# A change to a kernel

A Trainium2 kernel in raw Bass. Each change is traced through the code before it is run; then its result is given, and at the end why.

## The inputs

From the reference program:

~~~python
kernel_name = 'mk_vit_tower_d1_tok_img1024_r4_1e1252'
~~~

The reference program's inputs, by name, type and shape:

~~~text
x: float32 [8, 3, 256, 256]
L0_tok_scharr: float32 [2, 1, 3, 3]
L0_attn_norm1_w: float32 [256]
L0_attn_norm1_b: float32 [256]
L0_attn_norm2_w: float32 [256]
L0_attn_norm2_b: float32 [256]
L0_attn_wq: float32 [256, 256]
L0_attn_wk: float32 [256, 256]
L0_attn_wv: float32 [256, 256]
L0_attn_wo: float32 [256, 256]
L0_attn_w1: float32 [1024, 256]
L0_attn_b1: float32 [1024]
L0_attn_w2: float32 [256, 1024]
L0_attn_b2: float32 [256]
L0_attn_ls1: float32 [256]
L0_attn_ls2: float32 [256]
L0_ffn_gate_w: float32 [16, 256]
L0_ffn_w1: float32 [16, 128, 256]
L0_ffn_w3: float32 [16, 128, 256]
L0_ffn_w2: float32 [16, 256, 128]
L0_ffn_sw1: float32 [128, 256]
L0_ffn_sw3: float32 [128, 256]
L0_ffn_sw2: float32 [256, 128]
~~~

## The kernel

This version passes the check below. Parts that the changes do not touch are left out, as marked.

~~~python
from contextlib import ExitStack
import numpy as np
import concourse.bass as bass
from concourse import mybir
F32 = mybir.dt.float32
F32R = mybir.dt.float32r
I32 = mybir.dt.int32
BF16 = mybir.dt.bfloat16
ALU = mybir.AluOpType
ACT = mybir.ActivationFunctionType
AX = mybir.AxisListType
P = 128
NIMG, NCH, D = 8, 3, 256
T = 256
NT = T // P
KC = D // P
TILES = NIMG * NT
HEADS, HD = 16, 16
# ... lines 19 to 26 left out
NBLK = NIMG * T // BLK
BT = BLK // P
GRAY = (0.2989, 0.587, 0.114)
EPS = 1e-5
ROOT_BITS = float(0x5F3759DF)
MASKED = -1e30
NG = 4
# ... lines 34 to 46 stand in the diff
def build(nc, x, shift, scharr_rows, scharr, ident, ident16, mask0, mask1, rope_cos_t, rope_sin_t,
          wqkT, wvT, woT, ls1_rows, n1w, n1b, n2w, n2b, w1T, b1, w2T, b2_rows, ls2_rows,
          gateT, e13T, e2T, out):
    with ExitStack() as ctx:
        def sb(name, shape, dt=F32, until=ctx):
            return until.enter_context(nc.sbuf_tensor(name, shape, dt))
        def ps(name, shape):
            return ctx.enter_context(nc.psum_tensor(name, shape, F32))
        sem = {n: ctx.enter_context(nc.semaphore(n)) for n in STAGES}
# ... lines 56 to 59 left out
        wo = sb("wo", [P, KC, D])
        ls1 = sb("ls1", [P, D])
        ls2 = sb("ls2", [P, D])
        b2 = sb("b2", [P, D])
        norm_wb = sb("norm_wb", [P, 4, KC])
        w1 = sb("w1", [P, KC, FFN])
        b1c = sb("b1c", [P, FC])
        w2 = sb("w2", [P, FC, D])
        gate = sb("gate", [P, KC, EXPERTS])
        Hb = sb("Hb", [P, TILES, D])
        XT = sb("XT", [P, KC, NIMG * T], F32R)
        XTlow = sb("XTlow", [P, KC, NIMG * T], F32R)
        stats3 = sb("stats3", [P, 2, NT, 6])
        mv3 = sb("mv3", [P, 2, NT, 2])
        vars3 = sb("vars3", [P, 1, NT])
        root3 = sb("root3", [P, 3, 1, NT])
        with ExitStack() as phase:
            xin = sb("xin", [P, 2, NCH, NT, D], until=phase)
            gray = sb("gray", [P, 2, NT, D + 2], until=phase)
            halo = sb("halo", [3, 2, NT, D], until=phase)
            edge = sb("edge", [P, 2, NT, D], until=phase)
            xhat = sb("xhat", [P, NT, D], until=phase)
            hT = sb("hT", [P, KC, T], until=phase)
# ... lines 83 to 90 left out
            wqk = sb("wqk", [P, KC, 2 * D], until=phase)
            wv = sb("wv", [P, KC, D], until=phase)
# ... lines 93 to 95 left out
            QKT = sb("QKT", [P, 2, 2, PAIRS, T], F32R, phase)
# ... lines 97 to 100 left out
            AO = sb("AO", [P, 2, NT, D], until=phase)
            x1 = sb("x1", [P, 2, NT, D], until=phase)
            x2 = sb("x2", [P, NT, D], until=phase)
            aoT = sb("aoT", [P, KC, T], until=phase)
            wos = sb("wos", [P, NT, D], until=phase)
            xhat2 = sb("xhat2", [P, NT, D], until=phase)
            h2 = sb("h2", [P, KC, T], until=phase)
# ... lines 108 to 112 left out
            root2 = sb("root2", [P, 3, 1, NT], until=phase)
        w13 = sb("w13", [P, 2, KC, 2 * HID])
        we2 = sb("we2", [P, 2, D])
        w1high = sb("w1high", [P, KC, FFN], F32R)
        w1low = sb("w1low", [P, KC, FFN], F32R)
        w2high = sb("w2high", [P, FC, D], F32R)
        w2low = sb("w2low", [P, FC, D], F32R)
# ... lines 120 to 126 stand in the diff
        gatelow = sb("gatelow", [P, KC, EXPERTS], F32R)
        logitsT = sb("logitsT", [EXPERTS, BLK])
        gmax = sb("gmax", [P, BT])
        gsh = sb("gsh", [P, BT, EXPERTS])
        gexp = sb("gexp", [P, BT, EXPERTS + TOPK])
        top8 = sb("top8", [P, BT, 8])
        keys = sb("keys", [P, BT, 8])
# ... lines 134 to 138 left out
        w13high = sb("w13high", [P, 2, KC, 2 * HID], F32R)
        w13low = sb("w13low", [P, 2, KC, 2 * HID], F32R)
        we2high = sb("we2high", [P, 2, D], F32R)
        we2low = sb("we2low", [P, 2, D], F32R)
# ... lines 143 to 152 left out
        def wait_apart(eng, signal, value, carrier):
            eng.wait_ge(signal, value)
            if not isinstance(value, int):
                eng.sem_inc(carrier, 1)
# ... lines 157 to 161 left out
        later_constants = (
            (wo[:], woT), (ls1[:], ls1_rows), (norm_wb[:, 2], n2w), (norm_wb[:, 3], n2b),
            (w1[:], w1T), (b1c[:], b1), (w2[:], w2T), (b2[:], b2_rows), (ls2[:], ls2_rows), (gate[:], gateT))
        def at(n, count):
            return slice(n, n + count) if isinstance(n, int) else bass.ds(n, count)
        xv = x.rearrange("i c (t p) d -> p i c t d", p=P)
        ov = out.rearrange("i (t p) d -> p (i t) d", p=P)
        x_loaded = (sem["x_loaded0"], sem["x_loaded1"])
        halo_loaded = (sem["halo_loaded0"], sem["halo_loaded1"])
        w_loaded = (sem["w_loaded0"], sem["w_loaded1"])
# ... lines 172 to 178 stand in the diff
        @block.sync
        def _(sp):
            def load_x(i, u):
                w(sp, sem["gray_ready"], i - 1)
                for c in range(NCH):
                    sp.dma_start(xin[:, u, c], xv[:, at(i, 1), c].rearrange("p i t d -> p (i t) d")
                                 ).then_inc(x_loaded[u], 16)
            def load_halo(m, u):
                sp.wait_ge(sem["gray_ready"], m + 1)
                for t in range(NT):
                    row = gray[(0, P - 1)[t]:(1, P)[t], u, 1 - t, :]
                    shifts = bass.AP(tensor=row.tensor, offset=row.offset, ap=[row.ap[0], [1, 3], [1, D]])
# ... lines 191 to 205 left out
            for dst, src in later_constants:
                sp.dma_start(dst, src).then_inc(sem["const_b"], 16)
            def load_expert(e, u):
                w(sp, sem["we_low"], 2 * (e - 1))
                sp.dma_start(w13[:, u], e13T[:, at(e, 1)].rearrange("p e c h -> p (e c) h")).then_inc(w_loaded[u], 16)
                sp.dma_start(we2[:, u], e2T[:, at(e, 1)].rearrange("p e d -> p (e d)")).then_inc(w_loaded[u], 16)
            load_halo(1, 1)
            with sp.Fori(1, NIMG // 2) as j:
# ... lines 214 to 222 left out
            for b in range(NBLK):
                sp.wait_ge(sem["acc_ready"], CREDIT_ACC + BT * (NBLK * EXPERTS + b + 1))
                sp.dma_start(ov[:, BT * b:BT * b + BT], Hb[:, BT * b:BT * b + BT]).then_inc(sem["out_stored"], 16)
            sp.wait_ge(sem["out_stored"], 16 * NBLK)
        @block.gpsimd
        def _(pool):
            pool.sem_inc(sem["h2T_low"], CREDIT_LOW)
            pool.sem_inc(sem["base_ready"], CREDIT_LOW)
            pool.memset(halo_band[:], 0.0).then_inc(sem["memset_done"], 1)
            pool.memset(gray[:], 0.0).then_inc(sem["memset_done"], 1)
            pool.wait_ge(sem["memset_done"], 2)
            def make_gray(i, u):
                w(pool, sem["conv_done"], 2 * (i - 1))
                wait_apart(pool, x_loaded[u], 8 * NCH * (i - u) + 16 * NCH, sem["pool_carrier"])
# ... lines 237 to 245 stand in the diff
                w(pool, sem["rope_low"], 4 * (m - 1) + 2 * t + 2)
                pool.tensor_tensor(qkr[:, t], rcos[:, t], rsin[:, t], ALU.add).then_inc(sem["rope_ready"], 1)
            def rope_low(m, t):
                for qk, (high, low) in enumerate(((slice(0, 4, 2), slice(1, 4, 2)), (slice(0, 2), slice(2, 4)))):
                    pool.wait_ge(sem["rope_high"], 4 * m + 2 * t + qk + 1)
                    pool.tensor_tensor(qks[:, t, qk, :, low], qkr[:, t, qk].unsqueeze(2).broadcast_to([P, HEADS, 2, HD]),
                                       qks[:, t, qk, :, high].bitcast(F32), ALU.subtract).then_inc(sem["rope_low"], 1)
            def residual(l, u):
                pool.wait_ge(sem["wo_scaled"], l + 1)
                pool.wait_ge(sem["base_ready"], CREDIT_LOW + l)
# ... lines 256 to 262 stand in the diff
                pool.tensor_tensor(XTlow[:, :, at_l], h2[:], XT[:, :, at_l].bitcast(F32), ALU.subtract
                                   ).then_inc(sem["h2T_low"], 1)
            def step(i, u, front, tail, gray_next):
                if gray_next:
                    make_gray(i + 2, u)
                if tail:
                    residual(i - 1, 1 - u)
                if front:
                    for t in range(NT):
                        rope_add(i + 1, t)
                    for t in range(NT):
# ... lines 274 to 286 stand in the diff
                step(2 * j + 2, 0, True, True, True)
            step(NIMG - 3, 1, True, True, True)
            step(NIMG - 2, 0, True, True, False)
            pool.wait_ge(sem["w1_high"], 1)
            pool.tensor_tensor(w1low[:], w1[:], w1high[:].bitcast(F32), ALU.subtract).then_inc(sem["w1_low"], 1)
            residual(NIMG - 2, 0)
            pool.wait_ge(sem["w2_high"], 1)
            pool.tensor_tensor(w2low[:], w2[:], w2high[:].bitcast(F32), ALU.subtract).then_inc(sem["w2_low"], 1)
            h2_low(NIMG - 2)
            pool.sem_inc(sem["hidden_low"], CREDIT_HIDDEN)
            def block_low(b, columns):
                for f in columns:
                    pool.wait_ge(sem["hidden_high"], FC * b + f + 1)
                    pool.tensor_tensor(Glow[:, f], gelu[:, f % 2], G[:, f].bitcast(F32), ALU.subtract
                                       ).then_inc(sem["hidden_low"], 1)
            block_low(0, range(0, 2))
            residual(NIMG - 1, 1)
            block_low(0, range(2, FC - 1))
            h2_low(NIMG - 1)
# ... lines 306 to 315 left out
            def hidden_low(n, q):
# ... lines 317 to 321 left out
            pool.sem_inc(sem["hid_low"], CREDIT_HID)
            hidden_low(0, 0)
            hidden_low(1, 1)
            with pool.Fori(0, EXPERTS // 2) as j:
                for q in range(2, 2 * NBLK + 2):
                    hidden_low(2 * NBLK * j + q, q)
                    if q % NBLK in (2, 3):
                        weights_low(2 * j + q // NBLK + 1, (q // NBLK + 1) % 2, q % NBLK - 2)
            for q in range(2, NBLK):
                hidden_low(NBLK * EXPERTS + q, q)
        @block.tensor
        def _(pe):
# ... lines 334 to 339 left out
            def conv(m, v):
# ... lines 341 to 343 left out
                for f in range(2):
                    for dx in range(3):
                        pe.matmul(Fb[f][:], band[:, f, dx], gray[:, v, :, dx:dx + D], start=(dx == 0), stop=False)
                    for t in range(NT):
                        mm = pe.matmul(Fb[f][:, t * D:t * D + D], halo_band[:, f, t],
                                       halo[:, v, t],
                                       start=False, stop=(t == NT - 1))
                    mm.then_inc(sem["conv_done"], 1)
            def turn(dst, src):
                for c in range(KC):
                    for t in range(NT):
                        mm = pe.transpose(dst[:, c * T + t * P:c * T + t * P + P], src[:, t, c * P:c * P + P], idf[:])
                return mm
            def project(dst, src, weights):
                for t in range(NT):
                    for c in range(KC):
                        mm = pe.matmul(dst[:, t * D:t * D + D], src[:, c, t * P:t * P + P], weights[:, c],
                                       start=(c == 0), stop=(c == KC - 1))
                return mm
            def norm_turn(m):
                pe.wait_ge(sem["xhat_ready"], NT * (m + 1))
                w(pe, sem["aoT_copied"], m - 1)
                turn(Fb[0], xhat).then_inc(sem["xT_done"], 1)
            def project_qk(m, t):
                if t == 0:
                    pe.wait_ge(sem["hT_ready"], KC * (m + 1))
                    w(pe, sem["wo_scaled"], m - 1)
                for c in range(KC):
                    mm = pe.matmul(Fb[1 - t][:], hT[:, c, t * P:t * P + P], wqk[:, c],
                                   start=(c == 0), stop=(c == KC - 1))
# ... lines 374 to 377 left out
            def turn_qk(m, n):
                t, qk, half = n // 4, n // 2 % 2, n % 2
# ... lines 380 to 382 left out
                if n == 1:
                    pe.wait_ge(sem["rope_terms"], 6 * m + 6)
                    w(pe, sem["h2_ready"], KC * (m - 1))
                if n >= 2:
                    pe.wait_ge(sem["qkT_dve"] if half else sem["qkT_act"], 4 * m + n // 2)
                for j in range(4):
                    heads = slice(8 * half + 2 * j, 8 * half + 2 * j + 2)
                    mm = pe.transpose(Fb[1 - half][:, j * P:j * P + P],
                                      qks[:, t, qk, heads].rearrange("p h a d -> p (h a d)").bitcast(F32), idf[:])
                mm.then_inc(sem["qkT_done"], 1)
            def heads_out(l, v, front):
                pe.wait_ge(sem["ao_ready"], NG * (l + 1))
                if front:
                    pe.wait_ge(sem["abs_ready"], 2 * (l + 3))
                else:
                    pe.wait_ge(sem["h2_ready"], KC * l)
                turn(Fb[0], AO[:, v]).then_inc(sem["aoT_done"], 1)
            def project_out(l):
                pe.wait_ge(sem["aoT_copied"], l + 1)
                project(Fb[1], aoT, wo).then_inc(sem["wo_done"], 1)
            def norm2_turn(l, front):
                pe.wait_ge(sem["xhat2_ready"], NT * (l + 1))
                if front:
                    pe.wait_ge(sem["rope_terms"], 6 * (l + 3))
                turn(Fb[0], xhat2).then_inc(sem["x2T_done"], 1)
            def scores(i, u, n):
# ... lines 409 to 418 left out
                m = (msk0 if k == 0 else msk1)[:].unsqueeze(1).broadcast_to([P, len(heads), keys])
                pe.matmul(S[k][:].rearrange("p (h k) -> p h k", k=keys), idb[:], m, start=True, stop=False)
                r = slice(ROWS * (g % 2), ROWS * (g % 2) + ROWS)
                for slot, j in enumerate(heads):
                    pair = 4 * (g // 2) + j
                    mm = pe.matmul(S[k][:, slot * keys:slot * keys + keys],
                                   QKT[r, u, 0, pair, 0:P] if k == 0 else QKT[r, u, 0, pair, P:T],
# ... lines 426 to 451 left out
            def step(i, u, front, tail):
                for n in range(UNITS):
# ... lines 454 to 456 left out
                    if front and n == 0:
                        conv(i + 1, 1 - u)
                    if tail and n == 1:
                        heads_out(i - 1, 1 - u, front)
                    if tail and n == 2:
                        project_out(i - 1)
                    if front and n == 4:
                        project_qk(i + 1, 0)
                        project_qk(i + 1, 1)
                    if front and n == 5:
                        project_v(i + 1)
                    if tail and n == 7:
                        norm2_turn(i - 1, front)
                    if front and n >= 8:
# ... lines 471 to 474 left out
                    if front and n == 3:
                        norm_turn(i + 1)
                if front:
# ... lines 478 to 480 left out
                if front:
                    scores(i + 1, 1 - u, 1)
            pe.wait_ge(sem["const_a"], 16 * len(first_constants))
            pe.wait_ge(sem["band_ready"], 6)
# ... lines 485 to 494 left out
            pe.wait_ge(sem["const_b"], 16 * len(later_constants))
            step(0, 0, True, False)
            with pe.Fori(0, (NIMG - 2) // 2) as j:
                step(2 * j + 1, 1, True, True)
                step(2 * j + 2, 0, True, True)
            step(NIMG - 1, 1, False, True)
            def hidden_layer(b, columns):
                for f in columns:
                    pe.wait_ge(sem["gelu_done"], CREDIT_GELU + FC * b + f - 3)
                    mm = in_parts(pe, bank[f % 4][:], (
                        ((part[:, c, f * P:f * P + P] for part in (w1high, w1low)),
# ... lines 506 to 512 stand in the diff
                    for t in range(2):
                        k = (2 * half + t) * P
                        mm = in_parts(pe, Y[half][:, t * D:t * D + D], [
                            ((part[:, f, k:k + P] for part in (G, Glow)),
                             (part[:, f] for part in (w2high, w2low)))],
                            f == 0 and t == 0, f == FC - 1 and t == 1)
                mm.then_inc(sem["ffn2_done"], 1)
            def turn_experts_input(b):
                for half in range(2):
                    pe.wait_ge(sem["xf_ready"], NT * (2 * b + half + 1))
                    if half == 0:
# ... lines 524 to 526 left out
                    turn(turn_bank[half], XF[:, half]).then_inc(sem["xfT_done"], 1)
            def gate_product(b):
                pe.wait_ge(sem["xfT_low"], 2 * b + 2)
                in_parts(pe, turn_bank[0][0:EXPERTS, :], (
                    ((part[:, c] for part in (gatehigh, gatelow)),
                     (part[:, c, at(b * BLK, BLK)] for part in (XT, XTlow))) for c in range(KC))
# ... lines 533 to 539 left out
            pe.wait_ge(sem["w1_low"], 1)
            pe.wait_ge(sem["exp_done"], UNITS * NIMG)
            pe.wait_ge(sem["pT_copied"], UNITS * NIMG)
            hidden_layer(0, range(0, 1))
            heads_out(NIMG - 1, 1, False)
            hidden_layer(0, range(1, 2))
            project_out(NIMG - 1)
            hidden_layer(0, range(2, FC - 1))
            norm2_turn(NIMG - 1, False)
            hidden_layer(0, range(FC - 1, FC))
            pe.wait_ge(sem["w2_low"], 1)
            pe.wait_ge(sem["ao_ready"], NG * NIMG)
# ... lines 552 to 554 left out
            pe.wait_ge(sem["h2T_low"], CREDIT_LOW + NIMG)
# ... lines 556 to 563 left out
            def moe_hidden(n, q, e):
# ... lines 565 to 568 left out
                for which in range(2):
                    mm = in_parts(pe, bank[2 * which + q % 2][:], (
                        ((part[:, u, c, which * HID:which * HID + HID] for part in (w13high, w13low)),
                         (part[:, c, b * BLK:b * BLK + BLK] for part in (XT, XTlow))) for c in range(KC)))
                mm.then_inc(sem["moe_h_done"], 1)
            def moe_out(n, q, e):
# ... lines 575 to 577 left out
                for half in range(2):
                    pe.wait_ge(sem["acc_ready"], CREDIT_ACC + BT * (n - 2) + 2 * half + 2)
                    for t in range(2):
                        k = (2 * half + t) * P
                        mm = in_parts(pe, bank[4 + 2 * (q % 2) + half][:, t * D:t * D + D], [
                            ((part[:, q % 2, k:k + P] for part in (hidhigh, hidlow)),
                             (part[:, q // NBLK] for part in (we2high, we2low)))])
                    mm.then_inc(sem["moe_out_done"], 1)
            moe_hidden(0, 0, 0)
            moe_hidden(1, 1, 0)
# ... lines 588 to 594 stand in the diff
                for q in range(2 * NBLK):
                    moe_hidden(2 * NBLK * j + q + 2, (q + 2) % (2 * NBLK), 2 * j + (q + 2) // NBLK)
                    moe_out(2 * NBLK * j + q, q, 2 * j + q // NBLK)
            for q in range(NBLK):
                if q + 2 < NBLK:
                    moe_hidden(NBLK * EXPERTS + q + 2, q + 2, EXPERTS)
                moe_out(NBLK * EXPERTS + q, q, EXPERTS)
        @block.scalar
        def _(act):
            def edges(m):
                w(act, sem["h_ready"], m)
                for f in range(2):
                    act.wait_ge(sem["conv_done"], 2 * m + f + 1)
                    act.activation(edge[:, f], Fb[f][:].rearrange("p (t d) -> p t d", t=NT), ACT.Abs,
                                   scale=0.5).then_inc(sem["abs_ready"], 1)
            def norm_copy(m):
                act.wait_ge(sem["xT_done"], m + 1)
                w(act, sem["v_done"], m)
                for c in range(KC):
                    act.activation(hT[:, c], Fb[0][:, c * T:c * T + T], ACT.Identity,
                                   scale=norm_wb[:, 0, c:c + 1], bias=norm_wb[:, 1, c:c + 1]).then_inc(sem["hT_ready"], 1)
            def v_copy(m, v):
                act.wait_ge(sem["v_done"], m + 1)
                w(act, sem["pv_done"], UNITS * (m - 1))
                act.activation(V[:, v, :, :, 0:HD], Fb[1][:].rearrange("p (t h d) -> p t h d", t=NT, h=HEADS),
                               ACT.Identity).then_inc(sem["v_ready"], 1)
            def rope_high(m, t):
                act.wait_ge(sem["rope_ready"], NT * m + t + 1)
                w(act, sem["qkT_done"], 8 * m)
                for qk, high in enumerate((slice(0, 4, 2), slice(0, 2))):
                    act.activation(qks[:, t, qk, :, high], qkr[:, t, qk].unsqueeze(2).broadcast_to([P, HEADS, 2, HD]),
                                   ACT.Identity).then_inc(sem["rope_high"], 1)
            def qkT_copy(m, v, n):
                t, qk = n // 4, n // 2 % 2
                act.wait_ge(sem["qkT_done"], 8 * m + n + 1)
                act.activation(QKT[:, v, qk, 0:4, t * P:t * P + P], Fb[1][:].rearrange("p (j k) -> p j k", j=4),
                               ACT.Identity).then_inc(sem["qkT_act"], 1)
            def ao_copy(l):
# ... lines 633 to 646 stand in the diff
                act.wait_ge(sem["negmax_ready"], UNITS * i + n + 1)
                w(act, sem["pT_done"], UNITS * i + n - 1)
                for h in range(heads):
                    a = act.activation(prob[:, n % 2, h * keys:h * keys + keys], S[k][:, h * keys:h * keys + keys],
                                       ACT.Exp, bias=negmax[:, u, n, h:h + 1])
                a.then_inc(sem["exp_done"], 1)
            def step(i, u, front, tail):
                exps(i, u, 0)
                for n in range(UNITS):
                    if n + 1 < UNITS:
                        exps(i, u, n + 1)
                    if front and n == 0:
                        edges(i + 1)
                    if tail and n == 1:
                        ao_copy(i - 1)
                    if front and n == 3:
# ... lines 663 to 672 stand in the diff
            edges(0)
            norm_copy(0)
            act.wait_ge(sem["ones_set"], 1)
            v_copy(0, 0)
            for t in range(NT):
                rope_high(0, t)
            for n in range(0, 8, 2):
                qkT_copy(0, 0, n)
            act.wait_ge(sem["const_b"], 16 * len(later_constants))
            step(0, 0, True, False)
            with act.Fori(0, (NIMG - 2) // 2) as j:
                step(2 * j + 1, 1, True, True)
                step(2 * j + 2, 0, True, True)
            act.wait_ge(sem["conv_done"], 2 * NIMG)
            act.wait_ge(sem["h_ready"], NIMG)
            act.wait_ge(sem["v_done"], NIMG)
            act.wait_ge(sem["rope_ready"], NT * NIMG)
            act.activation(w1high[:], w1[:], ACT.Identity).then_inc(sem["w1_high"], 1)
            act.activation(w2high[:], w2[:], ACT.Identity).then_inc(sem["w2_high"], 1)
            step(NIMG - 1, 1, False, True)
            def hidden_layer(b, columns):
                for f in columns:
                    act.wait_ge(sem["ffn1_done"], FC * b + f + 1)
                    act.wait_ge(sem["hidden_low"], CREDIT_HIDDEN + FC * b + f - 1)
                    act.activation(gelu[:, f % 2], bank[f % 4][:], ACT.Gelu, bias=b1c[:, f:f + 1]
                                   ).then_inc(sem["gelu_done"], 1)
                    act.wait_ge(sem["gelu_done"], CREDIT_GELU + FC * b + f + 1)
                    act.activation(G[:, f], gelu[:, f % 2], ACT.Identity).then_inc(sem["hidden_high"], 1)
            def experts_input(b, half):
                r = 2 * b + half
                act.wait_ge(sem["xfT_done"], r + 1)
                act.activation(XT[:, :, at(r * T, T)], turn_bank[half][:].rearrange("p (c k) -> p c k", c=KC),
                               ACT.Identity).then_inc(sem["xfT_copied"], 1)
            def gate_copy(b):
                act.wait_ge(sem["gateT_done"], b + 1)
                w(act, sem["gate_done"], b)
                act.activation(logitsT[:], turn_bank[0][0:EXPERTS, :], ACT.Identity).then_inc(sem["gateT_copied"], 1)
            def gate_exp(b):
                act.wait_ge(sem["gate_shift"], b + 1)
                act.activation(gexp[:, :, 0:EXPERTS], gsh[:], ACT.Exp).then_inc(sem["gate_exp"], 1)
            act.sem_inc(sem["gelu_done"], CREDIT_GELU)
            act.wait_ge(sem["pv_done"], UNITS * NIMG)
            hidden_layer(0, range(0, 1))
# ... lines 716 to 721 stand in the diff
            act.activation(w13high[:, 0], w13[:, 0], ACT.Identity).then_inc(sem["we_high"], 1)
            act.activation(we2high[:, 0], we2[:, 0], ACT.Identity).then_inc(sem["we_high"], 1)
            with act.Fori(1, NBLK) as b:
                hidden_layer(b, range(0, FC - 1))
                experts_input(b - 1, 0)
                experts_input(b - 1, 1)
                hidden_layer(b, range(FC - 1, FC))
# ... lines 729 to 734 left out
            def hidden_high(n, q):
# ... lines 736 to 738 left out
                act.activation(hidhigh[:, q % 2], hid[:, q % 2], ACT.Identity).then_inc(sem["hid_high"], 1)
            def weights_high(e, u):
                act.wait_ge(w_loaded[u], 16 * (e - u) + 32)
                act.wait_ge(sem["moe_out_done"], CREDIT_OUT + 2 * NBLK * (e - 1))
                act.activation(w13high[:, u], w13[:, u], ACT.Identity).then_inc(sem["we_high"], 1)
                act.activation(we2high[:, u], we2[:, u], ACT.Identity).then_inc(sem["we_high"], 1)
# ... lines 745 to 749 left out
            hidden_high(0, 0)
            hidden_high(1, 1)
            gate_exp(NBLK - 1)
            with act.Fori(0, EXPERTS // 2) as j:
                for q in range(2, 2 * NBLK + 2):
                    gated(2 * NBLK * j + q, q)
                    hidden_high(2 * NBLK * j + q, q)
                    if q % NBLK == 2:
                        weights_high(2 * j + q // NBLK + 1, (q // NBLK + 1) % 2)
            for q in range(2, NBLK):
                gated(NBLK * EXPERTS + q, q)
                hidden_high(NBLK * EXPERTS + q, q)
        @block.vector
        def _(dve):
# ... lines 764 to 769 left out
            def inverse_root(v, r, m, done):
                y, a, b = r[:, 0], r[:, 1], r[:, 2]
                dve.tensor_scalar(y.bitcast(I32), v.bitcast(I32), -0.5, ROOT_BITS, ALU.mult, ALU.add
                                  ).then_inc(done, 1)
                for it in range(3):
                    dve.wait_ge(done, 10 * m + 3 * it + 1)
                    dve.scalar_tensor_tensor(out=a, in0=v, scalar=-0.5, in1=y, op0=ALU.mult, op1=ALU.mult
                                             ).then_inc(done, 1)
                    dve.wait_ge(done, 10 * m + 3 * it + 2)
                    dve.tensor_tensor(b, a, y, ALU.mult).then_inc(done, 1)
                    dve.wait_ge(done, 10 * m + 3 * it + 3)
                    dve.scalar_tensor_tensor(out=y, in0=b, scalar=1.5, in1=y, op0=ALU.add, op1=ALU.mult
                                             ).then_inc(done, 1)
                dve.wait_ge(done, 10 * m + 10)
            def tile_of(buf, m):
                return lambda t: buf[:, at(NT * m + t, 1)].rearrange("p a d -> p (a d)")
            def edge_sum(m):
                dve.wait_ge(sem["abs_ready"], 2 * (m + 1))
                dve.tensor_tensor(Hb[:, at(NT * m, NT)], edge[:, 0], edge[:, 1], ALU.add).then_inc(sem["h_ready"], 1)
                wait_apart(dve, sem["h_ready"], m + 1, sem["dve_carrier"])
                norm_stats(0, m, tile_of(Hb, m), sem["stats1"], sem["mv1"])
            def first_norms(m):
                v = mv[:, 0, :, 1]
                dve.wait_ge(sem["mv1"], NT * (m + 1))
                dve.tensor_scalar(vars1[:, 0], v, EPS, None, ALU.add).then_inc(sem["vars1"], 1)
                dve.tensor_scalar(vars1[:, 1], v, 1.0 + EPS, EPS * EPS, ALU.mult, ALU.add
# ... lines 796 to 798 left out
            def normalize_tokens(m, v):
                w(dve, sem["x2_ready"], m - 1)
                for t in range(NT):
                    dve.tensor_scalar(x1[:, v, t], tile_of(Hb, m)(t), mv[:, 0, t, 0:1],
                                      root1[:, 0, 0, t:t + 1], ALU.subtract, ALU.mult).then_inc(sem["x1_ready"], 1)
            def normalize_first(m):
                w(dve, sem["xT_done"], m)
                for t in range(NT):
                    dve.tensor_scalar(xhat[:, t], tile_of(Hb, m)(t), mv[:, 0, t, 0:1],
                                      root1[:, 0, 1, t:t + 1], ALU.subtract, ALU.mult).then_inc(sem["xhat_ready"], 1)
            def rope(m, t):
# ... lines 810 to 812 left out
                half = HD // 2
                cos = cosT[:, t].unsqueeze(2).broadcast_to([P, 2, HEADS, HD])
                sin = sinT[:, t].unsqueeze(2).broadcast_to([P, 2, HEADS, HD])
                dve.tensor_tensor(rcos[:, t], qk, cos, ALU.mult).then_inc(sem["rope_terms"], 1)
                dve.tensor_tensor(rsin[:, t, :, :, 0:half], qk[:, :, :, half:HD], sin[:, :, :, 0:half], ALU.mult
                                  ).then_inc(sem["rope_terms"], 1)
                dve.tensor_tensor(rsin[:, t, :, :, half:HD], qk[:, :, :, 0:half], sin[:, :, :, half:HD], ALU.mult
# ... lines 820 to 825 left out
            def scale_out(l):
                dve.wait_ge(sem["wo_done"], l + 1)
                dve.tensor_tensor(wos[:], Fb[1][:].rearrange("p (t d) -> p t d", t=NT),
                                  ls1[:].unsqueeze(1).broadcast_to([P, NT, D]), ALU.mult).then_inc(sem["wo_scaled"], 1)
            def second_stats(l):
                wait_apart(dve, sem["x2_ready"], l + 1, sem["dve_carrier"])
                norm_stats(1, l, lambda t: x2[:, t], sem["stats2"], sem["mv2"])
            def second_norm(l):
                dve.wait_ge(sem["mv2"], NT * (l + 1))
                dve.tensor_scalar(vars2[:, 0], mv[:, 1, :, 1], EPS, None, ALU.add).then_inc(sem["vars2"], 1)
                dve.wait_ge(sem["vars2"], l + 1)
                inverse_root(vars2[:], root2, l, sem["root2"])
                for t in range(NT):
                    dve.tensor_scalar(xhat2[:, t], x2[:, t], mv[:, 1, t, 0:1], root2[:, 0, 0, t:t + 1],
                                      ALU.subtract, ALU.mult).then_inc(sem["xhat2_ready"], 1)
# ... lines 841 to 850 left out
            def divide(i, u, g):
# ... lines 852 to 855 left out
                dve.tensor_tensor(ao, Ov[:, :, :, 0:HD], rinv[:, g].unsqueeze(3).broadcast_to([P, NT, 4, HD]),
                                  ALU.mult).then_inc(sem["ao_ready"], 1)
            def step(i, u, front, tail):
                for n in range(UNITS):
# ... lines 860 to 864 left out
                    if front and n == 0:
                        edge_sum(i + 1)
                    if front and n == 1:
                        first_norms(i + 1)
                    if front and n == 1:
                        normalize_first(i + 1)
                    if tail and n == 2:
                        scale_out(i - 1)
                    if tail and n == 3:
                        second_stats(i - 1)
                    if front and n in (4, 5):
                        rope(i + 1, n - 4)
                    if tail and n == 5:
                        second_norm(i - 1)
                    if front and n == 9:
                        normalize_tokens(i + 1, 1 - u)
                    if front and n >= 8:
                        qkT_copy(i + 1, 1 - u, 2 * (n - 8) + 1)
                if front:
                    row_max(i + 1, 1 - u, 0)
# ... lines 885 to 890 stand in the diff
                    dve.wait_ge(sem["band_part"], 6 * dy)
                for f in range(2):
                    for dx in range(3):
                        tap = schr[:, 9 * f + 3 * dy + dx:9 * f + 3 * dy + dx + 1]
                        o = band[:, f, dx]
                        done = sem["band_ready"] if dy == 2 else sem["band_part"]
                        if dy == 0:
                            dve.tensor_scalar(o, shf[:, dy], tap, None, ALU.mult).then_inc(done, 1)
                        else:
                            dve.scalar_tensor_tensor(out=o, in0=shf[:, dy], scalar=tap, in1=o,
                                                     op0=ALU.mult, op1=ALU.add).then_inc(done, 1)
# ... lines 902 to 912 left out
            dve.wait_ge(sem["const_b"], 16 * len(later_constants))
            step(0, 0, True, False)
            with dve.Fori(0, (NIMG - 2) // 2) as j:
                step(2 * j + 1, 1, True, True)
                step(2 * j + 2, 0, True, True)
            step(NIMG - 1, 1, False, True)
            scale_out(NIMG - 1)
            second_stats(NIMG - 1)
            second_norm(NIMG - 1)
# ... lines 922 to 934 stand in the diff
                for t in range(NT):
                    dve.bn_stats(stats3[:, half, t], tile_of(Hb, r)(t)).then_inc(sem["stats3"], 1)
                wait_apart(dve, sem["stats3"], NT * (r + 1), sem["dve_carrier"])
                for t in range(NT):
                    dve.bn_aggr(mv3[:, half, t], stats3[:, half, t]).then_inc(sem["mv3"], 1)
                dve.wait_ge(sem["mv3"], NT * (r + 1))
                dve.tensor_scalar(vars3[:, 0], mv3[:, half, :, 1], EPS, None, ALU.add).then_inc(sem["vars3"], 1)
                dve.wait_ge(sem["vars3"], r + 1)
                inverse_root(vars3[:], root3, r, sem["root3"])
                w(dve, sem["xfT_done"], 2 * b + half - 1)
                for t in range(NT):
                    dve.tensor_scalar(XF[:, half, t], tile_of(Hb, r)(t), mv3[:, half, t, 0:1],
                                      root3[:, 0, 0, t:t + 1], ALU.subtract, ALU.mult).then_inc(sem["xf_ready"], 1)
            def low_part(b, half):
                r = 2 * b + half
                dve.wait_ge(sem["xfT_copied"], r + 1)
                tokens = at(r * T, T)
                dve.tensor_tensor(XTlow[:, :, tokens], turn_bank[half][:].rearrange("p (c k) -> p c k", c=KC),
                                  XT[:, :, tokens].bitcast(F32), ALU.subtract).then_inc(sem["xfT_low"], 1)
            logits = gate_bank[:, 0:BT * EXPERTS].rearrange("p (k e) -> p k e", e=EXPERTS)
            def gate_shift(b):
# ... lines 956 to 959 left out
                dve.tensor_tensor(gsh[:], logits, gmax[:].unsqueeze(2).broadcast_to([P, BT, EXPERTS]),
                                  ALU.subtract).then_inc(sem["gate_shift"], 1)
            def combine(b):
# ... lines 963 to 967 left out
                dve.tensor_reduce(tsum[:], top8[:, :, 0:TOPK], AX.X, ALU.add).then_inc(sem["sum_ready"], 1)
# ... lines 969 to 973 left out
                dve.wait_ge(sem["replaced"], BT * (b + 1))
                dve.scalar_tensor_tensor(out=pick[:], in0=repl[:, :, 0:EXPERTS], scalar=-8.0,
                                         in1=gexp[:, :, 0:EXPERTS], op0=ALU.is_lt, op1=ALU.mult
                                         ).then_inc(sem["picked"], 1)
                dve.wait_ge(sem["picked"], b + 1)
                dve.wait_ge(sem["inv_ready"], b + 1)
                dve.tensor_tensor(comb[:, 0:EXPERTS, at(BT * b, BT)].rearrange("p e k -> p k e"), pick[:],
# ... lines 981 to 987 stand in the diff
            for k in range(TOPK):
                dve.memset(gexp[:, :, EXPERTS + k:EXPERTS + k + 1], -1.0 - k).then_inc(sem["keys_set"], 1)
                dve.memset(keys[:, :, TOPK + k:TOPK + k + 1], -1.0 - k).then_inc(sem["keys_set"], 1)
            dve.wait_ge(sem["keys_set"], 9)
            output_rows(0, 0)
            output_rows(0, 1)
            with dve.Fori(1, NBLK) as b:
                low_part(b - 1, 0)
# ... lines 996 to 1003 stand in the diff
                dve.tensor_tensor(hid[:, q % 2], silu[:, q % 2], bank[2 + q % 2][:], ALU.mult
                                  ).then_inc(sem["prod_ready"], 1)
            def accumulate(n, q, e):
                for t in range(BT):
                    if t % 2 == 0:
                        dve.wait_ge(sem["moe_out_done"], CREDIT_OUT + 2 * n + t // 2 + 1)
                    k = BT * (q % NBLK) + t
                    y = bank[4 + 2 * (q % 2) + t // 2][:, (t % 2) * D:(t % 2) * D + D]
                    dve.wait_ge(sem["acc_ready"], CREDIT_ACC + BT * (n - 1) + t)
                    dve.scalar_tensor_tensor(out=Hb[:, k], in0=y,
                                             scalar=comb[:, at(e, 1), k:k + 1].rearrange("p a b -> p (a b)"),
                                             in1=Hb[:, k], op0=ALU.mult, op1=ALU.add).then_inc(sem["acc_ready"], 1)
# ... lines 1016 to 1021 left out
            dve.sem_inc(sem["acc_ready"], CREDIT_ACC)
# ... lines 1023 to 1030 left out
def kernel(**inputs):
# ... lines 1032 to 1037 left out
    def rows(a):
        return np.ascontiguousarray(np.broadcast_to(a, (P, a.size)))
    def columns(a):
        return np.ascontiguousarray(a.reshape(-1, P).T)
# ... lines 1042 to 1049 left out
    angle = np.outer(np.arange(T, dtype=np.float32), inv_freq.astype(np.float32)).astype(np.float32)
# ... lines 1051 to 1061 left out
    arrays = {
# ... lines 1063 to 1065 left out
        "wqkT": chunks(np.concatenate([f[a + "wq"].T, f[a + "wk"].T], 1)), "wvT": chunks(f[a + "wv"].T),
        "woT": chunks(f[a + "wo"].T), "ls1_rows": rows(f[a + "ls1"]),
        "n1w": columns(f[a + "norm1_w"]), "n1b": columns(f[a + "norm1_b"]),
        "n2w": columns(f[a + "norm2_w"]), "n2b": columns(f[a + "norm2_b"]),
        "w1T": chunks(f[a + "w1"].T), "b1": columns(f[a + "b1"]), "w2T": chunks(f[a + "w2"].T),
        "b2_rows": rows(f[a + "b2"]), "ls2_rows": rows(f[a + "ls2"]), "gateT": chunks(f["L0_ffn_gate_w"].T),
        "e13T": np.ascontiguousarray(e13.reshape(EXPERTS + 1, KC, P, 2 * HID).transpose(2, 0, 1, 3)),
# ... lines 1073 to 1077 left out
    result = nc.dram_tensor("result", (NIMG, T, D), F32, kind="ExternalOutput").ap()
# ... lines 1079 to 1081 left out
~~~

## The check

Each version is built for the chip and then run in the instruction-level simulator with its race detector on. The run must end, and the outputs must be finite and agree with the reference within bounds. A version can fail by a data race, a semaphore race, a deadlock, NaN or inf, wrong values, a read of memory that it has not written, or a refusal by the build. The simulator fills memory that was never written with NaN and refuses most reads of bytes that still belong to an earlier tile.

## Change 1, to the kernel above

~~~diff
--- before.py
+++ after.py
@@ -34,13 +34,13 @@
 UNITS = 3 * NG
 STAGES = """
 x_loaded0 x_loaded1 halo_loaded0 halo_loaded1 halo_band_loaded filter_loaded const_a const_b w_loaded0 w_loaded1 memset_done pool_carrier dve_carrier pe_carrier ones_set
-gray_part gray_ready band_part band_ready conv_done abs_ready h_ready
+gray_first gray_part gray_ready band_part band_ready conv_done abs_ready h_ready
 stats1 mv1 vars1 root1 x1_ready xhat_ready
 xT_done hT_ready qk_done v_done rope_terms rope_ready rope_high rope_low v_ready qkT_done qkT_act qkT_dve
 scores_done negmax_ready exp_done pT_done pT_copied pv_done recip_ready ao_ready
-aoT_done aoT_copied wo_done wo_scaled x2_ready base_ready
+aoT_done aoT_copied wo_done wo_scaled x2_ready base_part base_ready bias_scaled
 stats2 mv2 vars2 root2 xhat2_ready x2T_done h2_ready h2T_ready h2T_low
-w1_high w1_low w2_high w2_low ffn1_done gelu_done hidden_high hidden_low ffn2_done ffn_bias ffn_scaled h3_ready stats3 mv3 vars3 root3 xf_ready
+w1_high w1_low w2_high w2_low ffn1_done gelu_done hidden_high hidden_low ffn2_done ffn_scaled h3_ready stats3 mv3 vars3 root3 xf_ready
 xfT_done xfT_copied xfT_low gate_high gate_low gateT_done gateT_copied gate_done gate_max gate_shift gate_exp top_ready keys_set keys_ready replaced picked
 sum_ready inv_ready combine_ready we_high we_low moe_h_done silu_done prod_ready hid_high hid_low moe_out_done acc_ready out_stored
 """.split()
@@ -120,7 +120,6 @@
         G = sb("G", [P, FC, BLK], F32R)
         Glow = sb("Glow", [P, FC, BLK], F32R)
         gelu = sb("gelu", [P, 2, BLK])
-        fb = sb("fb", [P, 2, 2, D])
         fs = sb("fs", [P, 2, 2, D])
         XF = sb("XF", [P, 2, NT, D])
         gatehigh = sb("gatehigh", [P, KC, EXPERTS], F32R)
@@ -172,7 +171,7 @@
         Y = [bank[4], bank[5]]
         turn_bank = [bank[6], bank[7]]
         gate_bank = bank[7]
-        CREDIT_GELU, CREDIT_BIAS = 4, 2
+        CREDIT_GELU, CREDIT_SCALED = 4, 2
         CREDIT_PROD, CREDIT_OUT, CREDIT_ACC = 2, 4, 8
         CREDIT_HIDDEN, CREDIT_HID, CREDIT_LOW = 2, 2, 1
         block = ctx.enter_context(nc.Block())
@@ -237,9 +236,9 @@
                 g = gray[:, u, :, 1:D + 1]
                 for c in range(NCH):
                     pool.tensor_scalar(xin[:, u, c], xin[:, u, c], GRAY[c], None, ALU.mult).then_inc(sem["gray_part"], 1)
-                pool.wait_ge(sem["gray_part"], 4 * i + 3)
+                pool.wait_ge(sem["gray_part"], 4 * i - 1)
                 pool.tensor_tensor(g, xin[:, u, 0], xin[:, u, 1], ALU.add).then_inc(sem["gray_part"], 1)
-                pool.wait_ge(sem["gray_part"], 4 * i + 4)
+                pool.wait_ge(sem["gray_part"], 4 * i)
                 pool.tensor_tensor(g, g, xin[:, u, 2], ALU.add).then_inc(sem["gray_ready"], 1)
             def rope_add(m, t):
                 pool.wait_ge(sem["rope_terms"], 3 * (NT * m + t + 1))
@@ -256,7 +255,10 @@
                 pool.tensor_tensor(x2[:], wos[:], x1[:, u], ALU.add).then_inc(sem["x2_ready"], 1)
                 pool.wait_ge(sem["x2_ready"], l + 1)
                 h = Hb[:, at(NT * l, NT)]
-                pool.tensor_tensor(h, h, x2[:], ALU.add).then_inc(sem["base_ready"], 1)
+                pool.tensor_tensor(h, h, x2[:], ALU.add).then_inc(sem["base_part"], 1)
+                pool.wait_ge(sem["base_part"], l + 1)
+                pool.tensor_tensor(h, h, b2[:].unsqueeze(1).broadcast_to([P, NT, D]), ALU.add
+                                   ).then_inc(sem["base_ready"], 1)
             def h2_low(l):
                 pool.wait_ge(sem["h2T_ready"], l + 1)
                 at_l = at(l * T, T)
@@ -274,13 +276,15 @@
                         rope_low(i + 1, t)
                 if tail:
                     h2_low(i - 1)
-            make_gray(0, 0)
             pool.memset(V[:], 1.0).then_inc(sem["ones_set"], 1)
             make_gray(1, 1)
             for t in range(NT):
                 rope_add(0, t)
             for t in range(NT):
                 rope_low(0, t)
+            pool.wait_ge(sem["const_b"], 16 * len(later_constants))
+            pool.tensor_tensor(b2[:], b2[:], ls2[:], ALU.mult).then_inc(sem["bias_scaled"], 1)
+            pool.wait_ge(sem["bias_scaled"], 1)
             step(0, 0, True, False, True)
             with pool.Fori(0, (NIMG - 4) // 2) as j:
                 step(2 * j + 1, 1, True, True, True)
@@ -506,7 +510,7 @@
                          (part[:, c, at(b * BLK, BLK)] for part in (XT, XTlow))) for c in range(KC)))
                     mm.then_inc(sem["ffn1_done"], 1)
             def output_layer(b, half):
-                pe.wait_ge(sem["ffn_bias"], CREDIT_BIAS + 2 * b + half - 1)
+                pe.wait_ge(sem["ffn_scaled"], CREDIT_SCALED + 2 * b + half - 1)
                 for f in range(FC):
                     if half == 0:
                         pe.wait_ge(sem["hidden_low"], CREDIT_HIDDEN + FC * b + f + 1)
@@ -588,7 +592,7 @@
             turn_experts_input(NBLK - 1)
             gate_product(NBLK - 1)
             turn_gate(NBLK - 1)
-            pe.wait_ge(sem["ffn_bias"], CREDIT_BIAS + 2 * NBLK)
+            pe.wait_ge(sem["ffn_scaled"], CREDIT_SCALED + 2 * NBLK)
             pe.wait_ge(sem["gate_shift"], NBLK)
             pe.sem_inc(sem["moe_out_done"], CREDIT_OUT)
             with pe.Fori(0, EXPERTS // 2) as j:
@@ -633,14 +637,15 @@
                 act.wait_ge(sem["aoT_done"], l + 1)
                 act.activation(aoT[:], Fb[0][:].rearrange("p (c k) -> p c k", c=KC), ACT.Identity
                                ).then_inc(sem["aoT_copied"], 1)
+            def h2_high(l):
+                act.wait_ge(sem["h2_ready"], KC * (l + 1))
+                act.activation(XT[:, :, at(l * T, T)], h2[:], ACT.Identity).then_inc(sem["h2T_ready"], 1)
             def norm2_copy(l):
                 act.wait_ge(sem["x2T_done"], l + 1)
                 act.wait_ge(sem["h2T_low"], CREDIT_LOW + l)
                 for c in range(KC):
                     act.activation(h2[:, c], Fb[0][:, c * T:c * T + T], ACT.Identity,
                                    scale=norm_wb[:, 2, c:c + 1], bias=norm_wb[:, 3, c:c + 1]).then_inc(sem["h2_ready"], 1)
-                act.wait_ge(sem["h2_ready"], KC * (l + 1))
-                act.activation(XT[:, :, at(l * T, T)], h2[:], ACT.Identity).then_inc(sem["h2T_ready"], 1)
             def exps(i, u, n):
                 k = n % 3
                 heads, keys = (4, P) if k == 0 else (2, 2 * P)
@@ -663,10 +668,12 @@
                         norm_copy(i + 1)
                     if front and n == 5:
                         v_copy(i + 1, 1 - u)
+                    if front and n in (6, 7):
+                        rope_high(i + 1, n - 6)
                     if tail and n == 7:
                         norm2_copy(i - 1)
-                    if front and n in (6, 7):
-                        rope_high(i + 1, n - 6)
+                    if tail and n == 10:
+                        h2_high(i - 1)
                     if front and n >= 8:
                         qkT_copy(i + 1, 1 - u, 2 * (n - 8))
             act.wait_ge(sem["const_a"], 16 * len(first_constants))
@@ -716,6 +723,7 @@
             ao_copy(NIMG - 1)
             hidden_layer(0, range(1, FC - 1))
             norm2_copy(NIMG - 1)
+            h2_high(NIMG - 1)
             hidden_layer(0, range(FC - 1, FC))
             act.activation(gatehigh[:], gate[:], ACT.Identity).then_inc(sem["gate_high"], 1)
             act.wait_ge(w_loaded[0], 32)
@@ -885,6 +893,14 @@
                 divide(i, u, NG - 1)
                 if front:
                     row_max(i + 1, 1 - u, 1)
+            dve.wait_ge(sem["memset_done"], 2)
+            dve.wait_ge(x_loaded[0], 16 * NCH)
+            g = gray[:, 0, :, 1:D + 1]
+            dve.tensor_scalar(g, xin[:, 0, 0], GRAY[0], None, ALU.mult).then_inc(sem["gray_first"], 1)
+            for c in (1, 2):
+                dve.wait_ge(sem["gray_first"], c)
+                dve.scalar_tensor_tensor(out=g, in0=xin[:, 0, c], scalar=GRAY[c], in1=g, op0=ALU.mult, op1=ALU.add
+                                         ).then_inc(sem["gray_first"] if c == 1 else sem["gray_ready"], 1)
             dve.wait_ge(sem["filter_loaded"], 16 * len(filters))
             for dy in range(3):
                 if dy:
@@ -922,13 +938,9 @@
             def output_rows(b, half):
                 r = 2 * b + half
                 dve.wait_ge(sem["ffn2_done"], r + 1)
-                y = fb[:, half]
-                dve.tensor_tensor(y, Y[half][:].rearrange("p (t d) -> p t d", t=2),
-                                  b2[:].unsqueeze(1).broadcast_to([P, 2, D]), ALU.add).then_inc(sem["ffn_bias"], 1)
-                dve.wait_ge(sem["ffn_bias"], CREDIT_BIAS + r + 1)
-                dve.tensor_tensor(fs[:, half], y, ls2[:].unsqueeze(1).broadcast_to([P, 2, D]),
-                                  ALU.mult).then_inc(sem["ffn_scaled"], 1)
-                dve.wait_ge(sem["ffn_scaled"], r + 1)
+                dve.tensor_tensor(fs[:, half], Y[half][:].rearrange("p (t d) -> p t d", t=2),
+                                  ls2[:].unsqueeze(1).broadcast_to([P, 2, D]), ALU.mult).then_inc(sem["ffn_scaled"], 1)
+                dve.wait_ge(sem["ffn_scaled"], CREDIT_SCALED + r + 1)
                 h = Hb[:, at(2 * r, 2)]
                 dve.tensor_tensor(h, h, fs[:, half], ALU.add).then_inc(sem["h3_ready"], 1)
                 wait_apart(dve, sem["h3_ready"], r + 1, sem["dve_carrier"])
@@ -981,7 +993,7 @@
                                   tinv[:].unsqueeze(2).broadcast_to([P, BT, EXPERTS]), ALU.mult
                                   ).then_inc(sem["combine_ready"], 1)
                 dve.wait_ge(sem["combine_ready"], b + 1)
-            dve.sem_inc(sem["ffn_bias"], CREDIT_BIAS)
+            dve.sem_inc(sem["ffn_scaled"], CREDIT_SCALED)
             dve.sem_inc(sem["prod_ready"], CREDIT_PROD)
             dve.wait_ge(sem["base_ready"], CREDIT_LOW + NIMG)
             dve.memset(comb[:, EXPERTS], 1.0).then_inc(sem["keys_set"], 1)
@@ -996,8 +1008,8 @@
                 low_part(b - 1, 1)
                 gate_shift(b - 1)
                 output_rows(b, 0)
+                output_rows(b, 1)
                 combine(b - 1)
-                output_rows(b, 1)
             def product(n, q):
                 dve.wait_ge(sem["silu_done"], n + 1)
                 dve.wait_ge(sem["hid_low"], CREDIT_HID + n - 1)
~~~

### Trace

1. Hunks in order.
   - STAGES: adds `gray_first`, `base_part`, `bias_scaled`; drops `ffn_bias`.
   - SBUF: `fb` goes.
   - `CREDIT_BIAS` becomes `CREDIT_SCALED`, still 2.
   - `make_gray`: waits on `gray_part` become 4i-1 and 4i.
   - `residual`: a third add, of `b2`, with `base_part`.
   - Pool prologue: `make_gray(0, 0)` goes; `b2 *= ls2` comes after a `const_b` wait.
   - PE: two waits move to `ffn_scaled`.
   - ACT: `h2_high` is split off and runs at n == 10; `rope_high` goes ahead of `norm2_copy`.
   - DVE prologue: computes gray image 0, increments `gray_first`, then `gray_ready`.
   - `output_rows`: one multiply from PSUM by `ls2`.
   - DVE credit goes to `ffn_scaled`; `combine(b - 1)` moves after `output_rows(b, 1)`.

2. `gray_part` counts. Image 1 is now first: three multiplies make 3 and the wait is 4-1 = 3. The add makes 4 and the wait is 4. Image 2: 7, then 8. Image 7: 27, then 28. All match.

3. Contents of gray image 0. DVE waits `memset_done` 2, so the pool's zeroing of `gray` has completed. It waits `x_loaded[0]` 48, which is three DMAs of 16. The first op raises `gray_first` to 1; c = 1 waits 1 and raises it to 2; c = 2 waits 2 and raises `gray_ready`. Each in-place read of `g` follows a semaphore, as the Trainium skill's VectorE page requires for a same-engine read after write. The sum is the same weighted sum. Both operands are SBUF float32 and start at partition 0.

4. Could xin slot 0 be overwritten under DVE? `load_x(2, 0)` waits `gray_ready` 1, but in the queue it comes after `load_halo(1, 1)`, which waits 2. A value of 2 needs both the DVE and the pool increment. Pool's `make_gray(2, 0)` waits `x_loaded0` 24*2+48 = 96 and `conv_done` 2. That reuse closes.

5. Who increments `gray_ready` now? For image 0 it is DVE, in the new lines; for images 1 to 7 it is pool, in `make_gray`. Before the change one engine queue made every increment. Is pool's image 1 increment ordered after DVE's? Pool's list is: `memset_done` wait, V memset, `make_gray(1, 1)`. There, `w(pool, sem["conv_done"], 0)` asks for nothing beyond zero. `x_loaded[1]` must reach 48, then `gray_part` 3 and 4, which are pool's own. Pool has no wait on `gray_first` or on any other result of DVE.

6. Does the load of image 1 supply the order? `load_x(1, 1)` calls `w(sp, sem["gray_ready"], 0)`, which is satisfied from the start. Only its place relative to `load_halo(0, 0)` in SP's queue could order it, and that place is in left-out lines 191 to 205. If it is issued after the halo's wait for 1, the chain holds; if before, nothing holds it.

7. What follows without that order? SP's `load_halo(0, 0)` waits `gray_ready >= 1`. Pool's image 1 increment could meet it while DVE still writes `gray[:, 0]`. The halo DMA would then read unfinished rows. Before this change pool's own sequence made value 1 mean image 0. The other split stages of this kernel, `qkT_act` and `qkT_dve`, give each engine its own semaphore; here one semaphore is shared between two engines. No printed line closes this one.

8. Bias arithmetic. The old result was Hb + (Y + b2)*ls2. The new one is Hb + b2*ls2 + Y*ls2, equal up to rounding. `b2` and `ls2` land by `const_b`, which pool waits for in full. `bias_scaled` 1 is waited before `step(0, ...)`, so every `residual` reads scaled bytes. DVE no longer reads `b2`. SP issues `later_constants` before `load_halo(1, 1)`, and pool has already finished image 1, so no cycle forms.

9. `residual`: the x2 add takes `base_part` to l+1, the wait is l+1, and the third add raises `base_ready`. For l = 0 the values are 1, 1, then `base_ready` 2; for l = 7 `base_ready` is 9, which DVE's wait CREDIT_LOW + NIMG = 9 expects. Closed.

10. `ffn_scaled`. After the credit it is 2. r = 0 takes it to 3 and the wait is 2+0+1 = 3. PE for b = 1, half 0 waits 2+2-1 = 3, the read of Y[0] from block 0; half 1 waits 4. At the end PE waits 2+2*NBLK, the full total. `fs[:, half]` is reused only after the `h3_ready` wait of its previous row pair. DVE reads one PSUM operand, which is legal.

11. `h2_high`. In step i, ACT writes `h2` at n = 7 and reads it at n = 10 after `h2_ready` KC*i. The next `norm2_copy(l)` waits `h2T_low` 1+l, which comes from pool's `h2_low(l - 1)` after `h2T_ready` l. Pool reaches `h2_low` at the end of its step, and ACT needs nothing from it between 7 and 10. The last image calls both in sequence.

12. `rope_high(i + 1, 1)` before `norm2_copy(i - 1)`: it needs pool's `rope_add`, fed by DVE's `rope` at n = 5, which comes ahead of `second_norm`. None of those needs h2 of i-1. No cycle is printed.

13. `combine(b - 1)` after `output_rows(b, 1)`: the latter needs `ffn2_done` and `xfT_done` 2b, neither of which comes from `combine` in printed lines. The PE and ACT loop bodies are partly left out, so this order cannot be checked entirely.

14. Weighing. Counts, bias, `ffn_scaled` and the ACT moves close. The one open place is `gray_ready` value 1, which increments from DVE and from pool can both meet. Its only possible order lies in SP's left-out prologue, and printed lines show none. The forecast is a semaphore race there, found before any data consequence, with real room for a pass if SP issues image 1 after the first halo.

Verdict before the run: it fails with a semaphore race (chance of passing: 37 in 100).

### Result

The version failed with a semaphore race.

~~~text
SemaphoreRace: Pool (I-214) increments semaphore 117:gray_ready from 1 to 2 and is not ordered after SP (I-76)'s wait for it >= 1, which can be met by DVE (I-3665) (incremented it to 1) and also by this update: on hardware the wait may pass after either.
~~~

## Trying a fix

Steps 5 to 7 found this fault: I-214 is Pool's image 1 add, I-3665 DVE's image 0 op, and SP's I-76 waits for one. Pool must count DVE's `gray_ready` increment before `make_gray(1, 1)`; its later images then follow in sequence.

~~~diff
--- before.py
+++ after.py
@@ -278,4 +278,5 @@
                     h2_low(i - 1)
             pool.memset(V[:], 1.0).then_inc(sem["ones_set"], 1)
+            pool.wait_ge(sem["gray_ready"], 1)
             make_gray(1, 1)
             for t in range(NT):
~~~

Only DVE can raise `gray_ready` to 1 before Pool passes the new wait, so Pool's increment to 2 follows the increment SP counted. No cycle forms: DVE needs only `memset_done` 2, already raised by Pool, and `x_loaded0` 48. No count or space total changes. The remaining risk is a second fault hidden so far, chiefly the moved `combine(b - 1)` against left-out PE and ACT lines. Chance of passing: 85 in 100.

The patched version passed the check.

The run confirms that ordering Pool's image 1 increment after DVE's removes the race, and it showed no second fault; the patched version was not run on a chip. The patch cures the fault. "Pool must count DVE's `gray_ready` increment before `make_gray(1, 1)`" asks too much: before its last add is enough. The earlier wait also holds back image 1's multiplies and first add until DVE's image 0 is done, which the fault does not call for.

## Why change 1 failed

An increment that could meet a wait without being counted must be ordered after that wait or after the increments the wait counted. The patch supplies the second order. Before the change `make_gray(0, 0)` came first in Pool's own queue, so value 1 always meant image 0.

A run on a chip could go wrong: SP may copy halo rows from `gray[:, 0]` before DVE has finished them. The call `load_halo(0, 0)` is not printed, so that I-76 is its wait is inferred from the printed body of `load_halo`. The Trainium skill's overview says that engines run in parallel and synchronize only through semaphores.

The trace in hindsight. The forecast before the first run was right. Step 5 decided it, by listing Pool's waits before image 1's increment, and step 7 gave the consequence. The result settles step 6's doubt: SP's left-out prologue supplies no order.

Step 11 is false where it says of pool that "ACT needs nothing from it between 7 and 10". At n = 8 and 9 `qkT_copy` waits for `qkT_done`, and PE transposes `qks`, whose low slices Pool writes in `rope_low`. That call stands before `h2_low`, so no cycle follows from it. PE's own wait before those transposes is in left-out lines.

Step 4 places `load_x(2, 0)` after `load_halo(1, 1)`, but its call is not printed. Step 13 rested on partly left-out loop bodies. The patched version keeps the moves of both steps 11 and 13, and it passed.

To carry over. When an item of a counted sequence moves to another engine but keeps raising the shared semaphore, check for each wait whether every increment that it does not count is ordered after that wait, or after the increments which that wait counts; otherwise that count no longer says which item is ready.
